# Source view of the batch-1 row transposes: the quantised byte rows that the SP queue's DMA transposes read

A Trainium2 kernel in raw Bass, reviewed for correctness before it was run.

## The reference

~~~python
import numpy as np
import jax
import jax.numpy as jnp
def _softmax(x, axis=-1):
    return jax.nn.softmax(x, axis=axis)
def _gelu(x):
    return jax.nn.gelu(x, approximate=True)
def _silu(x):
    return jax.nn.silu(x)
def _sigmoid(x):
    return jax.nn.sigmoid(x)
def _layernorm(x, axis=-1, eps=1e-05):
    m = jnp.mean(x, axis=axis, keepdims=True)
    v = jnp.var(x, axis=axis, keepdims=True)
    return (x - m) / jnp.sqrt(v + eps)
def _scatter_add(tgt, idx, src, axis=0):
    return tgt.at[idx].add(src)
def _segment_sum(src, seg, n):
    return jax.ops.segment_sum(src, seg, n)
kernel_name = 'mk_xattn_ffn_d1_seqx_r2_272f84'
def setup_inputs(seed: int=0):
    np.random.seed(seed)
    _w = jnp.asarray
    def _rec_inputs():
        import jax
        import jax.numpy as jnp
        _rk = jax.random.key(seed)
        x = -0.000125 + 0.9999 * jax.random.normal(jax.random.fold_in(_rk, 1), (2, 1024, 2048), jnp.float32)
        _lenS = 1024 - jax.random.randint(jax.random.fold_in(_rk, 7), (2,), 0, max(1, 1024 // 4) + 1, jnp.int32)
        _lenS2 = 2048 - jax.random.randint(jax.random.fold_in(_rk, 8), (2,), 0, max(1, 2048 // 4) + 1, jnp.int32)
        _ctx_4096P = jax.random.normal(jax.random.fold_in(_rk, 11), (2, 16, 2048), jnp.float32)
        _ctx_4096c = jax.random.dirichlet(jax.random.fold_in(_rk, 511), 0.3 * jnp.ones((16,), jnp.float32), (2, 2048))
        _ctx_4096t = jnp.einsum('bsk,bkd->bsd', _ctx_4096c, _ctx_4096P)
        _ctx_4096t = _ctx_4096t * jax.lax.rsqrt(jnp.mean(jnp.square(_ctx_4096t)) + 1e-12) * 0.953939
        ctx_4096 = -5.72187e-05 + 0.999849 * (_ctx_4096t + 0.3 * jax.random.normal(jax.random.fold_in(_rk, 611), (2, 2048, 2048), jnp.float32))
        return (x, ctx_4096)
    x, ctx_4096 = _rec_inputs()
    def _L0_xattn_setup():
        import jax, jax.numpy as jnp
        import numpy as np
        QMIN = 0.0
        QMAX = 255.0
        def fake_quant(x, scale, zp):
            s = scale.reshape(())
            z = zp.reshape(())
            q = jnp.clip(jnp.round(x / s + z), QMIN, QMAX)
            return (q - z) * s
        key = jax.random.key(seed)
        k1, k2 = jax.random.split(key)
        B, M, K, N = (4, 1024, 2048, 2048)
        x1 = jax.random.normal(k1, (B, M, K), dtype=jnp.float32)
        x2 = jax.random.normal(k2, (B, K, N), dtype=jnp.float32)
        x1_scale = jnp.full((1,), 8.0 / 255.0, dtype=jnp.float32)
        x1_zp = jnp.full((1,), 128.0, dtype=jnp.float32)
        x2_scale = jnp.full((1,), 8.0 / 255.0, dtype=jnp.float32)
        x2_zp = jnp.full((1,), 128.0, dtype=jnp.float32)
        return {'x1': x1, 'x2': x2, 'x1_scale': x1_scale, 'x1_zp': x1_zp, 'x2_scale': x2_scale, 'x2_zp': x2_zp}
    _L0_xattn_all = _L0_xattn_setup()
    _L0_xattn_in = {k: v for k, v in _L0_xattn_all.items() if k in ('x1_scale', 'x1_zp', 'x2_scale', 'x2_zp')}
    del _L0_xattn_all
    def _L0_ffn_setup():
        import jax, jax.numpy as jnp
        import numpy as np
        B, S, D, O, E, R = (2, 2048, 2048, 2048, 8, 16)
        TOP_K = 2
        SCALING = 32.0 / 16.0
        key = jax.random.key(seed)
        k = jax.random.split(key, 6)
        x = jax.random.normal(k[0], (B, S, D), dtype=jnp.float32)
        W_base = jax.random.normal(k[1], (O, D), dtype=jnp.float32) * 0.02
        b_base = jax.random.normal(k[2], (O,), dtype=jnp.float32) * 0.02
        W_router = jax.random.normal(k[3], (E, D), dtype=jnp.float32) * 0.01
        lora_A = jax.random.normal(k[4], (E, R, D), dtype=jnp.float32) * (1.0 / np.sqrt(D))
        lora_B = jax.random.normal(k[5], (E, O, R), dtype=jnp.float32) * 0.02
        return {'x': x, 'W_base': W_base, 'b_base': b_base, 'W_router': W_router, 'lora_A': lora_A, 'lora_B': lora_B}
    _L0_ffn_all = _L0_ffn_setup()
    _L0_ffn_in = {k: v for k, v in _L0_ffn_all.items() if k in ('W_base', 'b_base', 'W_router', 'lora_A', 'lora_B')}
    del _L0_ffn_all
    return {'x': x, 'ctx_4096': ctx_4096, 'L0_xattn_x1_scale': _L0_xattn_in['x1_scale'], 'L0_xattn_x1_zp': _L0_xattn_in['x1_zp'], 'L0_xattn_x2_scale': _L0_xattn_in['x2_scale'], 'L0_xattn_x2_zp': _L0_xattn_in['x2_zp'], 'L0_ffn_W_base': _L0_ffn_in['W_base'], 'L0_ffn_b_base': _L0_ffn_in['b_base'], 'L0_ffn_W_router': _L0_ffn_in['W_router'], 'L0_ffn_lora_A': _L0_ffn_in['lora_A'], 'L0_ffn_lora_B': _L0_ffn_in['lora_B']}
def reference(x, ctx_4096, L0_xattn_x1_scale, L0_xattn_x1_zp, L0_xattn_x2_scale, L0_xattn_x2_zp, L0_ffn_W_base, L0_ffn_b_base, L0_ffn_W_router, L0_ffn_lora_A, L0_ffn_lora_B):
    import jax
    import jax.numpy as jnp
    def _L0_xattn_ref(x1, x2, x1_scale, x1_zp, x2_scale, x2_zp):
        import jax, jax.numpy as jnp
        import numpy as np
        QMIN = 0.0
        QMAX = 255.0
        def fake_quant(x, scale, zp):
            s = scale.reshape(())
            z = zp.reshape(())
            q = jnp.clip(jnp.round(x / s + z), QMIN, QMAX)
            return (q - z) * s
        q1 = fake_quant(x1, x1_scale, x1_zp)
        q2 = fake_quant(x2, x2_scale, x2_zp)
        return jnp.matmul(q1, q2)
    def _L0_ffn_ref(x, W_base, b_base, W_router, lora_A, lora_B):
        import jax, jax.numpy as jnp
        import numpy as np
        B, S, D, O, E, R = (2, 2048, 2048, 2048, 8, 16)
        TOP_K = 2
        SCALING = 32.0 / 16.0
        d = x.shape[-1]
        n_experts = W_router.shape[0]
        xf = x.reshape(-1, d)
        logits = xf @ W_router.T
        probs = jax.nn.softmax(logits, axis=-1)
        topk_p, topk_i = jax.lax.top_k(probs, TOP_K)
        topk_p = topk_p / jnp.sum(topk_p, axis=-1, keepdims=True)
        w = jnp.sum(jax.nn.one_hot(topk_i, n_experts, dtype=xf.dtype) * topk_p[..., None], axis=1)
        h = jnp.einsum('td,erd->ter', xf, lora_A)
        lora_out = jnp.einsum('ter,eor,te->to', h, lora_B, w) * SCALING
        base = x @ W_base.T + b_base
        return base + lora_out.reshape(x.shape[:-1] + (W_base.shape[0],))
    x = x + _L0_xattn_ref(_layernorm(x, axis=-1), ctx_4096, L0_xattn_x1_scale, L0_xattn_x1_zp, L0_xattn_x2_scale, L0_xattn_x2_zp)
    x = x + _L0_ffn_ref(_layernorm(x, axis=-1), L0_ffn_W_base, L0_ffn_b_base, L0_ffn_W_router, L0_ffn_lora_A, L0_ffn_lora_B)
    return x
_drawn_inputs = setup_inputs
def setup_inputs(seed=0):
    import zlib
    import numpy as np
    out = dict(_drawn_inputs(seed))
    spreads = {}
    factors = {'L0_ffn_b_base': 64.0, 'L0_ffn_W_router': 8.0, 'L0_ffn_lora_A': 8.0, 'L0_ffn_lora_B': 8.0}
    for name, (base, spread) in spreads.items():
        noise = np.random.default_rng([zlib.crc32(name.encode()), seed]).standard_normal(out[name].shape)
        drawn = base * np.exp(spread * noise) if base else spread * noise
        out[name] = jnp.asarray(drawn.astype(out[name].dtype))
    for name, factor in factors.items():
        out[name] = (out[name] * factor).astype(out[name].dtype)
    return out
~~~

## The kernel before

This version read memory that it had not written, or went out of bounds:

~~~text
RuntimeError: Attempt to read data for sbuf tensor q1w1_0_68 (id: 25) accessed memory that's potentially conflicting with
  - q1u1_0_64 (line 84, 
~~~

Parts that the change does not touch are left out, as marked.

~~~python
import concourse.bass as bass
from concourse import mybir
from contextlib import ExitStack
FP32 = mybir.dt.float32
FP16 = mybir.dt.float16
I32 = mybir.dt.int32
U8 = mybir.dt.uint8
ALU = mybir.AluOpType
ACT = mybir.ActivationFunctionType
AX = mybir.AxisListType
P = 128
BATCH = 2
TOKENS = 1024
D = 2048
KT = D // P
JT = D // P
CH = 512
NC = TOKENS // CH
W3 = 342
NCH = 3
QW = NCH * W3
PAIR = 2 * P
FOURS = [(0, PAIR, 2), (PAIR, PAIR, 4), (2 * PAIR, PAIR, 6), (3 * PAIR, QW - 3 * PAIR, 8)]
THREES = [(0, W3, 3), (W3, W3, 6), (2 * W3, W3, 8)]
# ... lines 25 to 28 left out
RING = 4
NQ = 3
TT = TOKENS // P
E, R = 8, 16
AR = E * R + E
AR1 = AR + 1
EPS = 1e-5
ROUND = 1.5 * 2.0 ** 23
SQRT_D = 46.0
SCALING = 2.0
HALF = KT // 2
PAIRS = KT // 2
STEPS = BATCH * JT
GROUPS = [[0, 1, 2]] + [[n] for n in range(3, JT)] + [[JT, JT + 1]] + [[n] for n in range(JT + 2, STEPS)]
ORDER = [(0, 0), (1, 0), (0, 1), (1, 1), (2, 0), (2, 1)] + [(n, c) for c in (2, 3) for n in range(3)]
ORDER += [(n, c) for g in GROUPS[1:] for c in range(NCH) for n in g]
POS = {nc_: i for i, nc_ in enumerate(ORDER)}
ROWS = BATCH * TT
LN_GROUPS = [(0, 1), (1, 1), (2, 1), (3, 2), (5, 2), (7, 1), (8, 2), (10, 2), (12, 2), (14, 2)]
LN_OF = {t0 + m: (g, m) for g, (t0, w) in enumerate(LN_GROUPS) for m in range(w)}
STATS_AT = {3: 11, 6: 12, 7: 13, 9: 14, 11: 15}
SCALE_AT = {4: 7, 8: 8, 12: 9}
STD_AT = {3: 7, 7: 8, 11: 9}
BYTES_AT = {3: 10, 5: 11, 7: 12, 9: 13, 11: 14, 13: 15}
POOL_ROWS = [2, 4, 6, 9]
POOL_AT = {0: 2, 1: 4, 2: 6, 4: 9}
LOAD_AT = {3: 11, 6: 12, 8: 13, 10: 14, 12: 15}
FOLD_AT = {JT: (0,), JT + 2: (1, 2), JT + 3: (3,), JT + 4: (4,), JT + 5: (5,), JT + 6: (6,), JT + 7: (7,)}
ON_ACT = [0, 1] + list(range(4, STEPS, 2))
ON_DVE = [n for n in range(STEPS) if n not in ON_ACT]
EXPONENT = 0x7F800000
UNITS = JT // 2
PRODUCTS = 7
HOLES = 4
W_SLOTS = 10
PLAIN = NC * JT
DIFF_AT = [2, 3, 4, 6, 7, 8, 10, 11]
FIRST_MADE = {12: (0, 1), 13: (2, 3), 14: (4,), 15: (5, 6)}
MADE = [(0, 0, 1), (1, 1, 1), (4, 2, 4), (2, 2, 4), (3, 0, 4), (5, 1, 1), (6, 3, 4)]
SUMS = (2, 3, 4, 5)
MADE_AT = {p: k for k, (p, _, _) in enumerate(MADE)}
QUARTERS = [(0, 0), (1, 1), (0, 1), (1, 0)]
TAKES = 7
QUARTER_AT = [0, 3, 5, 6]
FREED = [0, 1, 2, 3, 5, 6, 7]
def xattn_ffn(nc, x, xT, ctx, s1, z1, s2, z2, w_t, w_n, bias, ar, b_t, outT):
    es = ExitStack()
    with es:
# ... lines 77 to 84 left out
        def small(name, shape, dtype=FP32):
            n = 1
            for d in shape[1:]:
                n *= d
            return place(name, shape, dtype, take(name, n * (2 if dtype == FP16 else 4)))
        XB = [take(f"xb{b}", JT * 2 * TOKENS * 2) for b in range(BATCH)]
        Q = take("q", KT * QW * 2)
        C = take("c", 2 * KT * P * 4)
        CR = take("cr", NQ * KT * P * 2)
        CU = take("cu", KT * P)
        ACC = take("acc", TOKENS * 4)
        XT = take("xt", 3 * TOKENS * 4)
        x2p = [place(f"x2p{b}", [P, JT, 2, TOKENS], FP16, XB[b]) for b in range(BATCH)]
        q1T = [place("q1T0", [P, KT, QW], FP16, XB[1]), place("q1T1", [P, KT, QW], FP16, Q)]
        ROW_AT = [XB[0], XB[1] + KT * QW * 2]
        ROW_SLOTS = [7, 2]
        rows = [[place(f"rows{b}_{s}", [P, D], FP32, ROW_AT[b] + s * D * 4) for s in range(ROW_SLOTS[b])] for b in range(BATCH)]
        q1u = [[place(f"q1u{b}_{s}", [P, D], U8, ROW_AT[b] + ROW_SLOTS[b] * D * 4 + s * D) for s in range(2)] for b in range(BATCH)]
        q1w = [[place(f"q1w{b}_{s}", [P, D // 2], FP16, ROW_AT[b] + ROW_SLOTS[b] * D * 4 + s * D) for s in range(2)] for b in range(BATCH)]
        folded = place("folded", [P, HALF, TOKENS], FP16, ROW_AT[1])
        ar_f = place("ar_f", [P, KT, AR], FP32, ROW_AT[1] + 2 * D * 4 + 2 * D)
        q1t = [place(f"q1t{s}", [P, PAIRS, P], FP16, ROW_AT[1] + 2 * D * 4 + 2 * D + s * D) for s in range(2)]
        ctx_f = [place(f"ctx_f{s}", [P, KT * P], FP32, C + s * KT * P * 4) for s in range(2)]
        ctx_u = [place("ctx_u0", [P, KT * P], U8, CU), place("ctx_u1", [P, KT * P], U8, XB[1] + JT * 2 * TOKENS * 2 - KT * P)]
        ctx_q = [place(f"ctx_q{s}", [P, KT, P], FP16, CR + s * KT * P * 2) for s in range(NQ)]
        xt = [place(f"xt{s}", [P, TOKENS], FP32, XT + s * TOKENS * 4) for s in range(3)]
        acc = place("acc", [P, TOKENS], FP32, ACC)
        ar_p = [small(f"ar_p{s}", [P, KT, AR1], FP16) for s in range(2)]
        w_p = [[place(f"w_p{s}_{h}", [P, KT, P], FP16, Q + (2 * s + h) * KT * P * 2) for h in range(2)] for s in range(2)]
        w_f = [place(f"w_f{s}", [P, HALF, P], FP32, Q + 4 * KT * P * 2 + s * HALF * P * 4) for s in range(2)]
        w_r = [place("w_r0", [P, D // 2], FP32, Q + 4 * KT * P * 2 + 2 * HALF * P * 4), place("w_r1", [P, D // 2], FP32, at["ar_p0"])]
# ... lines 116 to 123 left out
        xd = [place(f"xd{s}", [P, TOKENS], FP32, C + s * TOKENS * 4) for s in range(2)]
        xd_p = [place(f"xd_p{s}", [P, 2, TOKENS], FP16, C + (2 + s) * TOKENS * 4) for s in range(2)]
        w_q = [place(f"w_q{s}", [P, 2, CH], FP32, C + s * 2 * CH * 4) for s in range(4)]
        rstdB = place("rstdB", [P, TOKENS], FP32, CR)
        meanB = place("meanB", [P, TOKENS], FP32, CR + TOKENS * 4)
        shiftB = place("shiftB", [P, TOKENS], FP32, CR + 2 * TOKENS * 4)
        HW_AT = [CU, XT]
        hwT = [[place(f"hwT{b}_{h}", [P, TOKENS], FP16, HW_AT[b] + h * TOKENS * 2) for h in range(2)] for b in range(BATCH)]
        TAIL = CU + 2 * TOKENS * 2
        b_f = [place(f"b_f{s}", [P, P], FP32, TAIL + s * P * 4) for s in range(2)]
        b_p = [[place(f"b_p{s}_{h}", [P, P], FP16, TAIL + 2 * P * 4 + (2 * s + h) * P * 2) for h in range(2)] for s in range(2)]
        U_AT = [Q + 7 * CH * 8, Q + 7 * CH * 8 + CH * 4, XT + 2 * CH * 4, XT + 3 * CH * 4]
        u = [place(f"u{s}", [P, CH], FP32, U_AT[s]) for s in range(4)]
        sq = [place(f"sq{s}", [P, CH], FP32, XT + (4 + s) * CH * 4) for s in range(2)]
        SLOT_AT = [Q + n * CH * 8 for n in (6, 4, 5, 0, 1, 2)]
        w_slot = [place(f"w_slot{s}", [P, 2, 2, CH], FP16, SLOT_AT[s]) for s in range(W_SLOTS - HOLES)]
        p1c = place("p1c", [P, CH], FP32, Q + 3 * CH * 8)
        u2 = place("u2", [P, CH], FP32, Q + 3 * CH * 8 + CH * 4)
        u3 = place("u3", [P, CH], FP32, CU)
        ct = place("ct", [P, CH], FP32, CU + CH * 4)
        ident16 = small("ident16", [P, P], FP16)
        identF = small("identF", [P, P])
        ones16 = small("ones16", [P, P], FP16)
        onesF = small("onesF", [P, 1])
        stats = [small(f"stats{s}", [P, 4, 6]) for s in range(2)]
# ... lines 149 to 187 left out
        pair = [es.enter_context(nc.psum_tensor(f"pair{i}", [P, 2 * CH], FP32)) for i in range(4)]
        bank = [pair[i // 2][:, (i % 2) * CH:(i % 2 + 1) * CH] for i in range(8)]
        scratch = nc.dram_tensor("scratch", [8, P], FP32, kind="Internal").ap()
        x_kept = nc.dram_tensor("x_kept", [JT, P, TOKENS], FP32, kind="Internal").ap()
        xd_kept = nc.dram_tensor("xd_kept", [JT, P, 2, TOKENS], FP16, kind="Internal").ap()
        nat_rows = nc.dram_tensor("nat_rows", [BATCH, 3, TOKENS], FP32, kind="Internal").ap()
        def sem(name):
            return es.enter_context(nc.semaphore(name))
        par_landed = sem("par_landed")
        par_wide = sem("par_wide")
        par_turned = sem("par_turned")
        par_copied = sem("par_copied")
        par_step = sem("par_step")
        half_landed = sem("half_landed")
        const_ready = sem("const_ready")
        ones_set = sem("ones_set")
        rows_landed = [[sem(f"rows_landed{b}_{s}") for s in range(ROW_SLOTS[b])] for b in range(BATCH)]
        ln_stat = sem("ln_stat")
        ln_newton = sem("ln_newton")
        ln_var = sem("ln_var")
        ln_std = sem("ln_std")
        ln_scale = sem("ln_scale")
        q1_bytes = sem("q1_bytes")
        q1_bytes_pool = sem("q1_bytes_pool")
        q1_turned = sem("q1_turned")
        q1_moved = [sem(f"q1_moved{s}") for s in range(2)]
        q1T_copied = sem("q1T_copied")
        bound_step = sem("bound_step")
        bound_wide = sem("bound_wide")
        bound_turned = sem("bound_turned")
        xscale_ready = sem("xscale_ready")
        ctx_landed = [sem(f"ctx_landed{s}") for s in range(2)]
        ctx_bytes = sem("ctx_bytes")
        ctx_ready_act = sem("ctx_ready_act")
        ctx_ready_dve = sem("ctx_ready_dve")
        col_ready = sem("col_ready")
        col_added = sem("col_added")
        xt_landed = [sem(f"xt_landed{s}") for s in range(3)]
        x_stored = [sem(f"x_stored{s}") for s in range(3)]
        y_ready = sem("y_ready")
        y_taken = sem("y_taken")
        hi_done = sem("hi_done")
        sq_done = sem("sq_done")
        lo_done = sem("lo_done")
        acc_done = sem("acc_done")
        stat_ready = sem("stat_ready")
        fold_step = sem("fold_step")
        fold_ready = sem("fold_ready")
        ar_landed = sem("ar_landed")
        ar_max = sem("ar_max")
        ar_scaled = sem("ar_scaled")
        ar_hi = sem("ar_hi")
        ar_lo = sem("ar_lo")
        ar_summed = sem("ar_summed")
        asum_ready = sem("asum_ready")
        h_ready = sem("h_ready")
        nat_step = sem("nat_step")
        nat_std = sem("nat_std")
        route_step = sem("route_step")
        route_exp = sem("route_exp")
        hw_ready = sem("hw_ready")
        hw_step = sem("hw_step")
        nat_prev = sem("nat_prev")
        b_step = sem("b_step")
        pool_step = sem("pool_step")
        nat_ready = sem("nat_ready")
        h_step = sem("h_step")
        h_bound = sem("h_bound")
        h_spread = sem("h_spread")
        h_turned = sem("h_turned")
        h_split = sem("h_split")
        g_step = sem("g_step")
        nat_turned = sem("nat_turned")
        nat_copied = sem("nat_copied")
        nat_out = sem("nat_out")
        spread_landed = [sem(f"spread_landed{b}") for b in range(BATCH + 1)]
        wr_landed = [sem(f"wr_landed{s}") for s in range(2)]
        wf_landed = [sem(f"wf_landed{s}") for s in range(2)]
        b_landed = [sem(f"b_landed{s}") for s in range(2)]
        w_copied = sem("w_copied")
        w_summed = sem("w_summed")
        w_step = sem("w_step")
        w_bound = sem("w_bound")
        w_out = sem("w_out")
        w_in = sem("w_in")
        w_scaled = sem("w_scaled")
        w_hi = sem("w_hi")
        w_lo = sem("w_lo")
        g_ready = sem("g_ready")
        g_taken = sem("g_taken")
        u_step = sem("u_step")
        u_ready = sem("u_ready")
        stored = [sem(f"stored{s}") for s in range(4)]
        xr_landed = [sem(f"xr_landed{s}") for s in range(4)]
        lsc_ready = sem("lsc_ready")
        lora_taken = sem("lora_taken")
        xd_landed = sem("xd_landed")
        xd_step = sem("xd_step")
        xd_ready = sem("xd_ready")
        xd_hi = sem("xd_hi")
        xd_lo = sem("xd_lo")
        xd_stored = sem("xd_stored")
        xd_back = [sem(f"xd_back{s}") for s in range(4)]
        wq_landed = [sem(f"wq_landed{s}") for s in range(4)]
        us_step = sem("us_step")
        us_ready = sem("us_ready")
        wq_sum = sem("wq_sum")
        s_hi = sem("s_hi")
        s_lo = sem("s_lo")
        b2_landed = [sem(f"b2_landed{s}") for s in range(2)]
        b2_step = sem("b2_step")
        lsc2_ready = sem("lsc2_ready")
        product = sem("product")
        last_half = [sem(f"last_half{h}") for h in range(2)]
        last_step = sem("last_step")
        last_ready = [sem(f"last_ready{h}") for h in range(2)]
        p1_copied = sem("p1_copied")
        c_taken = sem("c_taken")
        MEAN, VE, STD, RS, RSX, MR, SH, NSM = range(8)
        H_BANKS = [[6, 0, 1], [2, 3, 4]]
        def h_tile(b, t):
            return bank[H_BANKS[b][t // 3]][:, (t % 3) * AR1:(t % 3 + 1) * AR1]
        def turned_bank(T):
            return bank[5 if T < TT and T % 2 else 6]
        def nat_bank(b):
            return bank[(7, 0)[b]]
        def h_turned_bank(b, c):
            return bank[(6, 0)[c] if b == 0 else (2, 3)[c]]
        def base_bank(m):
            return bank[(5, 7, 6, 0)[m % 4]]
        def bound_bank(i):
            return bank[(4, 6, 6)[i]][:, 0:P]
        def h_bound_bank(b):
            return bank[(1, 0)[b]][:, 3 * P:4 * P]
        def w_row(j, s):
            return w_r[s if j >= 2 else 0]
        def lora_bank(m):
            return bank[(1, 4)[m % 2]] if m < PLAIN else bank[(1, 4, 0)[(m - PLAIN) % 3]]
        PRODUCT_BANK = [2, 3, 5, 7, 6]
        def product_bank(i, p):
            return bank[PRODUCT_BANK[(PRODUCTS * i + p) % 5]]
        def w_of(i, p, part):
            s = (PRODUCTS * i + p) % W_SLOTS
            if s < HOLES:
                return x2p[1][:, 2 * s:2 * s + 2, part, CH:TOKENS]
            return w_slot[s - HOLES][:, part, :, :]
        first, second = slice(0, CH), slice(CH, TOKENS)
        X_OF = [(x2p[1], 0, first), (x2p[1], HALF, first), (x2p[0], 0, first), (x2p[0], HALF, second),
                (x2p[0], 0, second), (x2p[1], HALF, second), (x2p[0], HALF, first)]
        XD_AT = [2, 3, 4, 6]
        def x_of(p, k, part):
            t, k0, half = X_OF[p]
            return t[:, k0 + k, part, half]
        def out_at(m):
            if m < PLAIN - 4:
                return 0, m // NC, m % NC
            if m < PLAIN:
                return 0, JT - 2 + m % 2, (m - PLAIN + 4) // 2
            i, q = (m - PLAIN) // 4, (m - PLAIN) % 4
            h, c = QUARTERS[q]
            return 1, i + UNITS * h, c
        OUTS = PLAIN + 4 * UNITS
        LAST = [slice(h * CH // 2, (h + 1) * CH // 2) for h in range(2)]
        LAST_BANK = [2, 3]
        def kept(n):
            return len([m for m in range(JT, n + 1) if m % 3 == n % 3])
        def wait_ctx(engine, n):
            if n in ON_ACT:
                engine.wait_ge(ctx_ready_act, ON_ACT.index(n) + 1)
            else:
                engine.wait_ge(ctx_ready_dve, ON_DVE.index(n) + 1)
        def wait_bytes(engine, T):
            if T in POOL_ROWS:
                engine.wait_ge(q1_bytes_pool, POOL_ROWS.index(T) + 1)
            else:
                engine.wait_ge(q1_bytes, T + 1 - len([t for t in POOL_ROWS if t < T]))
        block = es.enter_context(nc.Block())
        @block.sync
        def _(sp):
            def load_rows(T):
                b = T // TT
                s, use = T % ROW_SLOTS[b], (T % TT) // ROW_SLOTS[b]
                if use:
                    wait_bytes(sp, T - ROW_SLOTS[b])
                if T == 0:
                    sp.dma_start(rows[b][s][:, 0:D // 2], x[T, :, 0:D // 2]).then_inc(half_landed, 16)
                    sp.dma_start(rows[b][s][:, D // 2:D], x[T, :, D // 2:D]).then_inc(rows_landed[b][s], 16)
                    return
                sp.dma_start(rows[b][s][:, :], x[T, :, :]).then_inc(rows_landed[b][s], 16)
            def load_ctx(n):
                if n >= 2:
                    sp.wait_ge(ctx_bytes, n - 1)
                sp.dma_start(ctx_f[n % 2][:, :], ctx[n // JT, n % JT, :, :, :].rearrange("p k n -> p (k n)")).then_inc(ctx_landed[n % 2], 16)
            def load_xt(n):
                if n >= 3:
                    sp.wait_ge(sq_done, n - 2)
                    sp.wait_ge(lo_done, n - 2)
                    if n - 3 >= JT:
                        sp.wait_ge(x_stored[n % 3], 16 * kept(n - 3))
                b, j = n // JT, n % JT
                sp.dma_start(xt[n % 3][:, :], xT[j * P:(j + 1) * P, b * TOKENS:(b + 1) * TOKENS]).then_inc(xt_landed[n % 3], 16)
            def turn_rows(T):
                wait_bytes(sp, T)
                if T - TT >= 2:
                    sp.wait_ge(q1T_copied, T - 1)
                sp.dma_start_transpose(q1t[T % 2][:, :, :], q1w[1][T % 2][:, :]).then_inc(q1_moved[T % 2], 16)
            load_rows(0)
            load_rows(1)
            load_rows(2)
            load_ctx(0)
            load_rows(3)
            load_rows(4)
            load_ctx(1)
            load_rows(5)
            load_rows(6)
            load_ctx(2)
            load_rows(7)
            load_xt(0)
            load_xt(1)
            load_ctx(3)
            load_xt(2)
            load_rows(TT)
            load_rows(TT + 1)
            sp.dma_start(bias_s[:, :], bias).then_inc(par_landed, 16)
            load_ctx(4)
            load_ctx(5)
            turn_rows(TT)
            load_rows(TT + 2)
            for n in range(3, STEPS):
                load_xt(n)
                if n + 3 < STEPS:
                    load_ctx(n + 3)
                if n == 3:
                    turn_rows(TT + 1)
                if n - 3 in BYTES_AT:
                    turn_rows(BYTES_AT[n - 3])
                if n in LOAD_AT:
                    load_rows(LOAD_AT[n])
                if n == JT + 2:
                    sp.wait_ge(q1T_copied, ROWS)
                    sp.dma_start(ar_f[:, :, :], ar).then_inc(ar_landed, 16)
            def load_wr(j, s):
                if j >= 2:
                    if j == 2:
                        sp.wait_ge(h_ready, BATCH * TT)
                    sp.wait_ge(w_summed, 2 * j)
                elif 2 * j + s:
                    sp.wait_ge(w_summed, 2 * j + s)
                sp.dma_start(w_row(j, s)[:, :], w_n[j * P:(j + 1) * P, s * (D // 2):(s + 1) * (D // 2)]).then_inc(wr_landed[s], 16)
            def load_wf(j):
                for s in range(2):
                    if j:
                        sp.wait_ge(w_lo, 2 * j - 1 + s)
                    sp.dma_start(w_f[s][:, :, :], w_t[j, :, s * HALF:(s + 1) * HALF, :]).then_inc(wf_landed[s], 16)
            def load_b(j):
                if j >= 2:
                    sp.wait_ge(b_step, 4 * j - 4)
                sp.dma_start(b_f[j % 2][:, :], b_t[:, j * P:(j + 1) * P]).then_inc(b_landed[j % 2], 16)
            def rows_out(b):
                sp.wait_ge(nat_copied, b + 1)
                sp.dma_start(nat_rows[b].rearrange("m (t p) -> (m t) p", p=P), natT[:, b, :]).then_inc(nat_out, 16)
            def rows_in(b, c):
                sp.wait_ge(nat_out, 16 * (b + 1))
                if b:
                    sp.wait_ge(u_ready, PLAIN - 2 + 2 * c)
                t = slice(c * CH, (c + 1) * CH) if b else slice(0, TOKENS)
                for m, dst in enumerate((rstdB, meanB, shiftB)):
                    sp.dma_start(dst[:, t], nat_rows[b, m:m + 1, t].to_broadcast([P, t.stop - t.start])).then_inc(spread_landed[b + c], 16)
            def load_x(m):
                b, j, c = out_at(m)
                sp.wait_ge(stored[m % 4], 16 * (m // 4))
                sp.dma_start(u[m % 4][:, :], x_kept[j, :, c * CH:(c + 1) * CH]).then_inc(xr_landed[m % 4], 16)
            def store(m):
                b, j, c = out_at(m)
                sp.wait_ge(u_ready, m + 1)
                sp.dma_start(outT[j * P:(j + 1) * P, b * TOKENS + c * CH:b * TOKENS + (c + 1) * CH], u[m % 4][:, :]).then_inc(stored[m % 4], 16)
            def load_xd(k):
                if k:
                    sp.wait_ge(xd_lo, 2 * k)
                else:
                    sp.wait_ge(h_turned, 2 * NC)
                    sp.wait_ge(h_spread, 2)
                    sp.wait_ge(nat_out, 32)
                    sp.wait_ge(hw_ready, 2)
                for s in range(2):
                    sp.dma_start(xd[s][:, :], x_kept[k + UNITS * s, :, :]).then_inc(xd_landed, 16)
            def store_xd(k):
                sp.wait_ge(xd_lo, 2 * k + 2)
                for s in range(2):
                    sp.dma_start(xd_kept[k + UNITS * s, :, :, :], xd_p[s][:, :, :]).then_inc(xd_stored, 16)
            def xd_load(s):
                k0, half, m = ((0, first, PLAIN - 2), (HALF, second, PLAIN), (0, second, PLAIN), (HALF, first, PLAIN - 2))[s]
                sp.wait_ge(xd_stored, 32 * UNITS)
                sp.wait_ge(g_ready, m)
                sp.wait_ge(u_step, 3 * m)
                for h in range(2):
                    sp.dma_start(x2p[0][:, k0:k0 + HALF, h, half],
                                 xd_kept[k0:k0 + HALF, :, h, half].rearrange("j p t -> p j t")).then_inc(xd_back[s], 16)
            def load_wq(i, s):
                if i == 0:
                    sp.wait_ge(xd_stored, 32 * UNITS)
                elif s == 0:
                    sp.wait_ge(s_lo, PRODUCTS * (i - 1) + 5)
                elif s == 1:
                    sp.wait_ge(s_lo, PRODUCTS * (i - 1) + 6)
                elif s == 2:
                    sp.wait_ge(wq_sum, 4 * i)
                else:
                    sp.wait_ge(s_lo, PRODUCTS * i)
                sp.dma_start(w_q[s][:, :, :].rearrange("p h c -> p (h c)"),
                             w_t[i + UNITS * (s // 2), :, (s % 2) * HALF:(s % 2 + 1) * HALF, :].rearrange("p k o -> p (k o)")
                             ).then_inc(wq_landed[s], 16)
            def load_b2(i):
                if i:
                    sp.wait_ge(b2_step, 4 * i)
                else:
                    sp.wait_ge(b_step, 4 * JT)
                for s in range(2):
                    j = i + UNITS * s
                    sp.dma_start(b_f[s][:, :], b_t[:, j * P:(j + 1) * P]).then_inc(b2_landed[s], 16)
            sp.wait_ge(y_ready, len(ORDER))
            load_wr(0, 0)
            load_wf(0)
            load_wr(0, 1)
            sp.wait_ge(stat_ready, BATCH)
            load_b(0)
            load_b(1)
            load_wr(1, 0)
            load_wr(1, 1)
            load_wf(1)
            for n in range(STEPS - 3, STEPS):
                sp.wait_ge(x_stored[n % 3], 16 * kept(n))
            sp.wait_ge(lo_done, STEPS)
            sp.wait_ge(acc_done, STEPS)
            rows_out(0)
            rows_in(0, 0)
            load_b(2)
            load_wr(2, 0)
            load_wr(2, 1)
            load_wf(2)
            rows_out(1)
            load_wr(3, 0)
            load_wr(3, 1)
            load_b(3)
            store(0)
            load_wr(4, 0)
            load_wr(4, 1)
            for j in range(1, JT):
                if j in DIFF_AT:
                    load_xd(DIFF_AT.index(j))
                if j == JT - 4:
                    for s in range(4):
                        load_wq(0, s)
                if j + 3 < JT:
                    load_b(j + 3)
                if j == JT - 1:
                    load_b2(0)
                    load_x(PLAIN)
                    xd_load(0)
                    xd_load(3)
                store(2 * j - 1)
                if j == JT - 1:
                    rows_in(1, 0)
                if j + 2 < JT:
                    load_wf(j + 2)
                if j + 4 < JT:
                    load_wr(j + 4, 0)
                    load_wr(j + 4, 1)
                store(2 * j)
                if j in DIFF_AT:
                    store_xd(DIFF_AT.index(j))
            for s in (0, 2, 1, 3):
                load_wq(1, s)
            xd_load(1)
            xd_load(2)
            load_x(PLAIN + 1)
            load_x(PLAIN + 2)
            for i in range(UNITS):
                m = PLAIN + 4 * i
                store(m - 1)
                if i == 0:
                    rows_in(1, 1)
                load_x(m + 3)
                store(m)
                if i + 1 < UNITS:
                    load_x(m + 4)
                    load_b2(i + 1)
                if i + 2 < UNITS:
                    load_wq(i + 2, 0)
                store(m + 1)
                if i + 1 < UNITS:
                    load_x(m + 5)
                if i + 2 < UNITS:
                    load_wq(i + 2, 2)
                    load_wq(i + 2, 1)
                    load_wq(i + 2, 3)
                store(m + 2)
                if i + 1 < UNITS:
                    load_x(m + 6)
            b, j, c = out_at(OUTS - 1)
            for h in range(2):
                sp.wait_ge(last_ready[h], 1)
                t0 = b * TOKENS + c * CH
                sp.dma_start(outT[j * P:(j + 1) * P, t0 + LAST[h].start:t0 + LAST[h].stop], u[(OUTS - 1) % 4][:, LAST[h]]).then_inc(stored[(OUTS - 1) % 4], 16)
            for s in range(4):
                sp.wait_ge(stored[s], 16 * (OUTS // 4 + (s == (OUTS - 1) % 4)))
        @block.scalar
        def _(act):
            A = nc.scalar
# ... lines 597 to 604 left out
            def ln_bytes_of(T):
# ... lines 606 to 608 left out
                if b and T - TT >= 2:
                    act.wait_ge(q1_moved[T % 2], 16 * ((T - TT) // 2))
                elif T % TT >= 2:
                    act.wait_ge(q1_turned, T - 1)
                A.activation(q1u[b][T % 2][:, :].rearrange("p (m k e) -> p m e k", e=2, k=P),
                             rows[b][T % ROW_SLOTS[b]][:, :].rearrange("p (m e k) -> p m e k", e=2, k=P), ACT.Identity,
                             bias=lnt[g % 2][:, 5, m:m + 1], scale=lnt[g % 2][:, 4, m:m + 1]).then_inc(q1_bytes, 1)
            def ln_copy(T):
                b, t = T // TT, T % TT
                if b:
                    act.wait_ge(q1_moved[T % 2], 16 * (t // 2 + 1))
                    turned = q1t[T % 2][:, :, :].rearrange("p m t -> p (m t)")
                else:
                    act.wait_ge(q1_turned, T + 1)
# ... lines 623 to 801 left out
        def _(dve):
            V = nc.vector
# ... lines 804 to 1432 left out
        def _(pool):
            G = nc.gpsimd
# ... lines 1435 to 1450 left out
            def row_bytes_of(T):
# ... lines 1452 to 1454 left out
                if b == 0 and T >= 2:
                    pool.wait_ge(q1_turned, T - 1)
                byte = q1u[b][T % 2][:, :].rearrange("p (m k e) -> p m e k", e=2, k=P)
                row = rows[b][T % ROW_SLOTS[b]][:, :].rearrange("p (m e k) -> p m e k", e=2, k=P)
                for q in range(4):
# ... lines 1460 to 1477 left out
        def _(pe):
            M = nc.tensor
# ... lines 1480 to 1485 left out
            def turn(T):
                b = T // TT
                wait_bytes(pe, T)
                if T >= 2:
                    pe.wait_ge(q1T_copied, T - 1)
                dst = turned_bank(T).bitcast(FP16)
                for m in range(PAIRS):
                    ins = M.transpose(dst[:, m * P:(m + 1) * P], q1w[b][T % 2][:, m * P:(m + 1) * P], ident16[:, :])
                ins.then_inc(q1_turned, 1)
            def row_sum(T):
# ... lines 1496 to 1713 left out
def kernel(**inputs):
# ... lines 1715 to 1720 left out
    W = g["L0_ffn_W_base"]
# ... lines 1722 to 1735 left out
    for name, a in arrays.items():
        a = np.ascontiguousarray(a)
        feeds[f"in_{name}"] = a
        args.append(nc.dram_tensor(f"in_{name}", a.shape, mb.dt.from_np(a.dtype), kind="ExternalInput").ap())
    args.append(nc.dram_tensor("outT", (D, BATCH * TOKENS), mb.dt.float32, kind="ExternalOutput").ap())
# ... lines 1741 to 1745 left out
~~~

## The change

The layer-normed rows of batch 1 are quantised to bytes, viewed as fp16 words that each hold two bytes, and turned by DMA transposes on the SP queue instead of on TensorE. The change lets the transpose read the byte tensor `q1u[1]` itself, bitcast to fp16, in place of the second tensor `q1w[1]` placed at the same address. The tensor that is read is then the tensor that ACT and Pool wrote. Addresses, semaphores and the order of the queue stay as they were.

~~~diff
--- before.py
+++ after.py
@@ -389,9 +389,9 @@
             def turn_rows(T):
                 wait_bytes(sp, T)
                 if T - TT >= 2:
                     sp.wait_ge(q1T_copied, T - 1)
-                sp.dma_start_transpose(q1t[T % 2][:, :, :], q1w[1][T % 2][:, :]).then_inc(q1_moved[T % 2], 16)
+                sp.dma_start_transpose(q1t[T % 2][:, :, :], q1u[1][T % 2][:, :].bitcast(FP16)).then_inc(q1_moved[T % 2], 16)
             load_rows(0)
             load_rows(1)
             load_rows(2)
             load_ctx(0)
~~~

## The check

The check is the build for the chip, then a run in the instruction-level simulator with its race detector on. The run must end, and the outputs must be finite and agree with the reference within bounds. The ways it can end:

A. it passes
B. a data race: two accesses to the same memory (SBUF, PSUM or DRAM) that nothing orders, a PSUM bank conflict among them
C. a semaphore race: a wait that different increments can meet, or an increment or clear that is not ordered with a wait and can change what the wait sees
D. deadlock or hang: instructions wait on each other for ever, whether the build finds the cycle, the simulator stops, or the run times out
E. NaN or inf turns up in an output or on the way
F. wrong values: finite, but they differ from the reference by more than the check allows
G. a read of memory that was never written or still holds another tile's data, or an access out of bounds
H. the build refuses the kernel: no space, an operand or instruction that the hardware rules do not allow, or a check of the builder such as low-precision accumulation
I. the chip stops the program with an error

## The review, before the run

**The tensor identity.** The earlier run stopped when `q1w1_0` was read over bytes belonging to `q1u1_0`. In the code shown nothing writes `q1w`. ACT's `ln_bytes_of` and Pool's `row_bytes_of` both write `q1u[b][T % 2]`, so the DMA source now carries the writer's name.

PE's `turn` still reads `q1w[0]`. The earlier run must have got past that: row 8's bytes need six ACT increments, and ACT makes row 7 only after `q1_turned` reaches 6. TensorE's alias reads therefore did not trip the check.

**Other owners of the bytes.** Offsets are from `ROW_AT[1]` = `XB[1]` + 32832.
- `rows1` and `folded` cover 0 to 16384.
- `q1u[1]` covers 16384 to 20480.
- `q1t` covers 20480 to 24576, and `ar_f` starts at 20480.
- `q1T0` ends exactly at `ROW_AT[1]`, and `ctx_u1` sits past the end of `ar_f`.

Besides `q1w[1]`, placed at the same address, only `x2p[1]` also covers `q1u[1]`. Its `j` rows are 4096 bytes, so the overlap is at about j = 12, in batch 1's output, long after the turns.

**Shape and layout.** `q1u[1][s]` is [128, 2048] bytes, and bitcast gives [128, 1024] fp16, the same shape as `q1w`. Bytes are stored as `(m k e)`, so word `m*128+k` holds k-tiles 2m and 2m+1. The destination `[P, PAIRS, P]` then matches PE's layout for batch 0.

The file already bitcasts fp32 to fp16, but this one widens. The innermost run is contiguous and even in length, and the offsets are multiples of 32 if `XB` is. The Trainium skill's page "DMA: Bandwidth & Descriptors" asks for a 2-byte dtype, HWDGE, an SBUF destination and a partition count that is a multiple of 16. All hold, provided the builder takes the dtype from the view.

**RAW on `q1u`.** `turn_rows` calls `wait_bytes(sp, T)`. For T=8 this is `q1_bytes >= 6` (rows 0, 1, 3, 5, 7, 8). For T=9 it is `q1_bytes_pool >= 4`. For T=10 it is `q1_bytes >= 7`. Each matches the producer's count.

**WAR on `q1u`.** ACT waits `q1_moved[T % 2] >= 16 * ((T - TT) // 2)`. T=10 and 11 need 16, and T=12 needs 32. Pool's row 9 is the first use of its slot.

**`q1t` and `q1_moved`.** The transpose of T waits `q1T_copied >= T-1`, so the copy of T-2 is done. That copy itself waited for `q1_moved`, so two transposes never fill one semaphore together. `ar_f` overwrites `q1t` only after `q1T_copied >= 16`.

**Progress.** `turn_rows(8)` stands before `load_rows(10)`, which already waits for the same bytes. `turn_rows(9)` at n=3 precedes `load_rows(11)`, again with the same wait. Rows 10 to 13 pair with `LOAD_AT` in the same way.

The extra condition is the copy count. Row 15 is turned at n=16, once `sq_done` and `lo_done` reach 14, so ACT's copy of row 15 must come after its column-13 work. The code that places the copies is not shown, and this edit does not change it.

**Transpose streams.** The only DMA transposes shown are on SP. If there are no others, the corruption from concurrent transpose streams that the same page warns of does not apply.

**Numerics.** Bytes lie around 128, so a high byte of 124 to 127 is common and many words are fp16 inf or NaN patterns. A transpose that moves bits is safe. A simulator step that tests or converts these values would not be. Batch 0 already sends such patterns through TensorE, but the DMA path has not yet completed a run.

**Least trust:** the widened source operand of `dma_start_transpose`. It must be accepted as a 2-byte operand, keep the identity of `q1u`, and carry NaN bit patterns unchanged. After that comes everything downstream of the first batch-1 transpose, which has not yet run with this path.

Chances: A 0.62, B 0.04, C 0.01, D 0.06, E 0.04, F 0.05, G 0.10, H 0.07, I 0.01.

Forecast: A

## The result

The version produced NaN or inf.

~~~text
NonfiniteError: q1u1_0_64 has 6509 nan elements, 4.965972900390625%
~~~

## The repair

A later version passed the same check. Against the failing version:

~~~diff
--- before.py
+++ after.py
@@ -1,15 +1,16 @@
 import concourse.bass as bass
 from concourse import mybir
 from contextlib import ExitStack
 FP32 = mybir.dt.float32
 FP16 = mybir.dt.float16
 I32 = mybir.dt.int32
+U16 = mybir.dt.uint16
 U8 = mybir.dt.uint8
 ALU = mybir.AluOpType
 ACT = mybir.ActivationFunctionType
 AX = mybir.AxisListType
 P = 128
 BATCH = 2
 TOKENS = 1024
 D = 2048
 KT = D // P
@@ -97,19 +98,19 @@
         x2p = [place(f"x2p{b}", [P, JT, 2, TOKENS], FP16, XB[b]) for b in range(BATCH)]
         q1T = [place("q1T0", [P, KT, QW], FP16, XB[1]), place("q1T1", [P, KT, QW], FP16, Q)]
         ROW_AT = [XB[0], XB[1] + KT * QW * 2]
         ROW_SLOTS = [7, 2]
         rows = [[place(f"rows{b}_{s}", [P, D], FP32, ROW_AT[b] + s * D * 4) for s in range(ROW_SLOTS[b])] for b in range(BATCH)]
         q1u = [[place(f"q1u{b}_{s}", [P, D], U8, ROW_AT[b] + ROW_SLOTS[b] * D * 4 + s * D) for s in range(2)] for b in range(BATCH)]
         q1w = [[place(f"q1w{b}_{s}", [P, D // 2], FP16, ROW_AT[b] + ROW_SLOTS[b] * D * 4 + s * D) for s in range(2)] for b in range(BATCH)]
         folded = place("folded", [P, HALF, TOKENS], FP16, ROW_AT[1])
         ar_f = place("ar_f", [P, KT, AR], FP32, ROW_AT[1] + 2 * D * 4 + 2 * D)
-        q1t = [place(f"q1t{s}", [P, PAIRS, P], FP16, ROW_AT[1] + 2 * D * 4 + 2 * D + s * D) for s in range(2)]
+        q1t = [place(f"q1t{s}", [P, PAIRS, P], U16, ROW_AT[1] + 2 * D * 4 + 2 * D + s * D) for s in range(2)]
         ctx_f = [place(f"ctx_f{s}", [P, KT * P], FP32, C + s * KT * P * 4) for s in range(2)]
         ctx_u = [place("ctx_u0", [P, KT * P], U8, CU), place("ctx_u1", [P, KT * P], U8, XB[1] + JT * 2 * TOKENS * 2 - KT * P)]
         ctx_q = [place(f"ctx_q{s}", [P, KT, P], FP16, CR + s * KT * P * 2) for s in range(NQ)]
         xt = [place(f"xt{s}", [P, TOKENS], FP32, XT + s * TOKENS * 4) for s in range(3)]
         acc = place("acc", [P, TOKENS], FP32, ACC)
         ar_p = [small(f"ar_p{s}", [P, KT, AR1], FP16) for s in range(2)]
         w_p = [[place(f"w_p{s}_{h}", [P, KT, P], FP16, Q + (2 * s + h) * KT * P * 2) for h in range(2)] for s in range(2)]
         w_f = [place(f"w_f{s}", [P, HALF, P], FP32, Q + 4 * KT * P * 2 + s * HALF * P * 4) for s in range(2)]
         w_r = [place("w_r0", [P, D // 2], FP32, Q + 4 * KT * P * 2 + 2 * HALF * P * 4), place("w_r1", [P, D // 2], FP32, at["ar_p0"])]
@@ -384,19 +385,19 @@
                     sp.wait_ge(lo_done, n - 2)
                     if n - 3 >= JT:
                         sp.wait_ge(x_stored[n % 3], 16 * kept(n - 3))
                 b, j = n // JT, n % JT
                 sp.dma_start(xt[n % 3][:, :], xT[j * P:(j + 1) * P, b * TOKENS:(b + 1) * TOKENS]).then_inc(xt_landed[n % 3], 16)
             def turn_rows(T):
                 wait_bytes(sp, T)
                 if T - TT >= 2:
                     sp.wait_ge(q1T_copied, T - 1)
-                sp.dma_start_transpose(q1t[T % 2][:, :, :], q1u[1][T % 2][:, :].bitcast(FP16)).then_inc(q1_moved[T % 2], 16)
+                sp.dma_start_transpose(q1t[T % 2][:, :, :], q1u[1][T % 2][:, :].bitcast(U16)).then_inc(q1_moved[T % 2], 16)
             load_rows(0)
             load_rows(1)
             load_rows(2)
             load_ctx(0)
             load_rows(3)
             load_rows(4)
             load_ctx(1)
             load_rows(5)
             load_rows(6)
~~~

## Which parts matter

Each of these was run through the same check:

- only the part of the repair at lines 7 to 7 (from `U8 = mybir.dt.uint8`) of the failing version: produced NaN or inf, as before
- the repair without its part at lines 106 to 106 (from `q1t = [place(f"q1t{s}", [P, PAIRS, P], FP16, ROW_AT[1] + 2 * D * 4 + 2`) of the failing version: was refused by the build ("AssertionError: assertion failed: out_dtype == in_dtype /   line 1742, in kernel: xattn_ffn(nc, *args) /   line 366, in xattn_ffn: @block.sync")
- the repair without its part at lines 393 to 393 (from `sp.dma_start_transpose(q1t[T % 2][:, :, :], q1u[1][T % 2][:, :].bitcas`) of the failing version: was refused by the build ("AssertionError: assertion failed: out_dtype == in_dtype /   line 1742, in kernel: xattn_ffn(nc, *args) /   line 366, in xattn_ffn: @block.sync")

## Why

The fault is the element type under which the DMA transpose reads its source: `sp.dma_start_transpose(q1t[T % 2][:, :, :], q1u[1][T % 2][:, :].bitcast(FP16))`. The tile holds quantised bytes, two to a 16-bit word. Read as fp16, a word whose high byte is 124 to 127 (0x7C to 0x7F) or 252 to 255 (0xFC to 0xFF) has an exponent of all ones. It is NaN unless its ten mantissa bits are all zero.

The message fits that reading. `q1u` is `[P, D]` bytes, 128 × 2048 = 262144. The fp16 view has 128 × 1024 = 131072 words, and 6509 / 131072 is exactly 4.965972900390625 %. So the tool counted 16-bit words, although the name it prints, `q1u1_0_64`, belongs to a U8 tensor. In the lines shown, the transpose is the only place that views this tensor as fp16.

The inputs predict the rate. The reference quantises with scale 8/255 and zero point 128, so a byte is about 31.875·x + 128, with x layer-normed and close to a unit normal.
- Bytes 124 to 127 span 4/31.875 = 0.1255 in x, around x = -0.078, where the density is about 0.398. That gives about 4.99 %, or some 6540 words.
- Bytes 252 to 255 need x above about 3.9 and add almost nothing.
- Infinity needs a zero low byte beside a high byte of 0x7C or 0xFC, which is very rare. That fits a message that speaks only of nan.

The first transpose on the SP queue is `turn_rows(TT)`, T = 8, which reads `q1u[1][0]`. That agrees with the tensor named.

The earlier version read the same bytes as FP16 through `q1w[1]`. It stopped first on the conflict between the two overlaid tensors. Naming the written tensor took that message away, and the finiteness check came next. That the earlier version would also have met this check is likely; not run.

The repair has three parts.
- `U16 = mybir.dt.uint16` is only the name. Alone it gave the same NaN result.
- `.bitcast(U16)` makes the source an integer view, in which no bit pattern is NaN.
- `q1t` placed as U16 makes the destination agree. Leaving out either this part or the bitcast was refused by the build with `out_dtype == in_dtype`.

All three are therefore needed together. The source view is what removes the NaN reading; the `q1t` line is there because the build wants equal types. The runs cannot separate those two roles further, since neither builds without the other.

No address, semaphore, wait or quantisation step changes. The repair does not alter the bytes. It declares them as the integers they are, so a finiteness check on a float operand no longer applies. Since the repaired version passes, the ordering, layout and later use of `q1t` were sound under that version.

The evidence does not settle why TensorE's fp16 reads of `q1w[0]`, which hold the same kind of words and stay in the repaired version, raise no objection. Nor does it show whether the failing version's values would have been right with the check off; not run.

## On a chip

Probably only the checker objects: the Trainium skill's page "DMA: Bandwidth & Descriptors" describes the transpose as a reordering of data, and ties a cast to a source type that differs from the destination type, while here both were FP16. No measurement shown covers NaN patterns through the DMA transpose. The same page gives the transpose's dtype as 2-byte (bf16, fp16) on the ucode path and does not name uint16; the repair's U16 passed this build and simulator, and no chip run of either version is shown.

## The review in hindsight

The review found the mechanism and then gave it 0.04. It wrote that "a high byte of 124 to 127 is common and many words are fp16 inf or NaN patterns", and that a simulator step testing such values would not be safe. Beside this it set "Batch 0 already sends such patterns through TensorE, but the DMA path has not yet completed a run."

What went wrong is the weight given to E; if it rested on TensorE's path, that is weak evidence for another instruction. What one checker accepts on a TensorE transpose says nothing about a DMA's source operand, and the sentence itself admits that the DMA path was untested.

"Many" was also never counted. Scale 8/255 and zero point 128 give about 5 % of words, so the first DMA transpose was certain to read thousands of NaN patterns under an fp16 type. The code shows that certainty before any run. It does not show that the simulator tests a DMA's source, so full confidence in E was not available, but E deserved more than G and H.

The checks on addresses, shapes, wait counts and the order of the queue are consistent with the repaired version, which passes with all of them unchanged. The line named as deserving least trust was the right one, including the phrase "carry NaN bit patterns unchanged".

## What to carry to other kernels

When a DMA moves packed integers through a wider view, prefer an integer type, after checking that the instruction's dtype rules allow it on the chip; a float view turns some bit patterns into NaN, and the simulator can stop on them even though the bytes are only being moved. Work out the share of NaN patterns from the value range, and do not infer from one engine's transpose that a DMA's operand will be accepted. Change source and destination types together, because the builder required them equal for the DMA transpose. When a change clears one tool message, look again at what the same instruction reads, since the first stop can hide the next.
